# Reordering start-up work on the scalar, vector and tensor engines around the first two tiles of the adaLN FFN kernel

A Trainium2 kernel in raw Bass, reviewed for correctness before it was run.

## The reference

~~~python
import numpy as np
import jax
import jax.numpy as jnp
def _softmax(x, axis=-1):
    return jax.nn.softmax(x, axis=axis)
def _gelu(x):
    return jax.nn.gelu(x, approximate=True)
def _silu(x):
    return jax.nn.silu(x)
def _sigmoid(x):
    return jax.nn.sigmoid(x)
def _layernorm(x, axis=-1, eps=1e-05):
    m = jnp.mean(x, axis=axis, keepdims=True)
    v = jnp.var(x, axis=axis, keepdims=True)
    return (x - m) / jnp.sqrt(v + eps)
def _scatter_add(tgt, idx, src, axis=0):
    return tgt.at[idx].add(src)
def _segment_sum(src, seg, n):
    return jax.ops.segment_sum(src, seg, n)
kernel_name = 'mk_adaln_ffn_d1_seqx_r4_7d5846'
def setup_inputs(seed: int=0):
    np.random.seed(seed)
    _w = jnp.asarray
    def _rec_inputs():
        import jax
        import jax.numpy as jnp
        _rk = jax.random.key(seed)
        x = -0.000125 + 0.9999 * jax.random.normal(jax.random.fold_in(_rk, 1), (64, 64, 1024), jnp.float32)
        _lenS = 64 - jax.random.randint(jax.random.fold_in(_rk, 7), (64,), 0, max(1, 64 // 4) + 1, jnp.int32)
        _lenS2 = 64 - jax.random.randint(jax.random.fold_in(_rk, 8), (64,), 0, max(1, 64 // 4) + 1, jnp.int32)
        cond_128 = 0.0061147 + 1.02565 * jax.random.normal(jax.random.fold_in(_rk, 11), (64, 128), jnp.float32)
        return (x, cond_128)
    x, cond_128 = _rec_inputs()
    def _L0_cond_setup():
        import jax, jax.numpy as jnp
        import numpy as np
        K = 8
        T = 1.0
        D_EMBD = 128
        IN_C = 64
        OUT_C = 64
        BS = 32
        H = 1024
        HID = 128
        key = jax.random.key(seed)
        ks = jax.random.split(key, 10)
        s = lambda fan_in: 1.0 / np.sqrt(fan_in)
        return {'x': jax.random.normal(ks[0], (BS, IN_C, H), dtype=jnp.float32), 'embedding': jax.random.normal(ks[1], (BS, D_EMBD), dtype=jnp.float32), 'W0': jax.random.normal(ks[2], (D_EMBD, HID), dtype=jnp.float32) * s(D_EMBD), 'b0': jnp.zeros((HID,), dtype=jnp.float32), 'W1': jax.random.normal(ks[3], (HID, HID), dtype=jnp.float32) * s(HID), 'b1': jnp.zeros((HID,), dtype=jnp.float32), 'W2': jax.random.normal(ks[4], (HID, K), dtype=jnp.float32) * s(HID), 'b2': jnp.zeros((K,), dtype=jnp.float32), 'weight': jax.random.normal(ks[5], (K, OUT_C, IN_C, 1), dtype=jnp.float32) * s(IN_C), 'bias_k': jax.random.normal(ks[6], (K, OUT_C), dtype=jnp.float32) * 0.1}
    _L0_cond_all = _L0_cond_setup()
    _L0_cond_in = {k: v for k, v in _L0_cond_all.items() if k in ('W0', 'b0', 'W1', 'b1', 'W2', 'b2', 'weight', 'bias_k')}
    del _L0_cond_all
    def _L0_ffn_setup():
        import jax, jax.numpy as jnp
        import numpy as np
        LORA_RANK = 16
        LORA_ALPHA = 16
        LORA_SCALE = LORA_ALPHA / LORA_RANK
        key = jax.random.key(seed)
        k1, k2, k3, k4, k5 = jax.random.split(key, 5)
        B, S, D_IN, D_OUT, N_LORA, R = (8, 512, 1024, 1024, 3, LORA_RANK)
        std = 1.0 / np.sqrt(D_IN)
        x = jax.random.normal(k1, (B, S, D_IN), dtype=jnp.float32)
        weight = jax.random.truncated_normal(k2, -3.0, 3.0, (D_OUT, D_IN), dtype=jnp.float32) * std
        bias = jax.random.normal(k3, (D_OUT,), dtype=jnp.float32) * 0.01
        lora_A = jax.random.normal(k4, (N_LORA, R, D_IN), dtype=jnp.float32) * std
        lora_B = jax.random.normal(k5, (N_LORA, D_OUT, R), dtype=jnp.float32) * 0.02
        lora_start_indices = jnp.arange(4, dtype=jnp.int64) * 2
        return {'x': x, 'weight': weight, 'bias': bias, 'lora_A': lora_A, 'lora_B': lora_B, 'lora_start_indices': lora_start_indices}
    _L0_ffn_all = _L0_ffn_setup()
    _L0_ffn_in = {k: v for k, v in _L0_ffn_all.items() if k in ('weight', 'bias', 'lora_A', 'lora_B', 'lora_start_indices')}
    del _L0_ffn_all
    return {'x': x, 'cond_128': cond_128, 'L0_cond_W0': _L0_cond_in['W0'], 'L0_cond_b0': _L0_cond_in['b0'], 'L0_cond_W1': _L0_cond_in['W1'], 'L0_cond_b1': _L0_cond_in['b1'], 'L0_cond_W2': _L0_cond_in['W2'], 'L0_cond_b2': _L0_cond_in['b2'], 'L0_cond_weight': _L0_cond_in['weight'], 'L0_cond_bias_k': _L0_cond_in['bias_k'], 'L0_ffn_weight': _L0_ffn_in['weight'], 'L0_ffn_bias': _L0_ffn_in['bias'], 'L0_ffn_lora_A': _L0_ffn_in['lora_A'], 'L0_ffn_lora_B': _L0_ffn_in['lora_B'], 'L0_ffn_lora_start_indices': _L0_ffn_in['lora_start_indices']}
def reference(x, cond_128, L0_cond_W0, L0_cond_b0, L0_cond_W1, L0_cond_b1, L0_cond_W2, L0_cond_b2, L0_cond_weight, L0_cond_bias_k, L0_ffn_weight, L0_ffn_bias, L0_ffn_lora_A, L0_ffn_lora_B, L0_ffn_lora_start_indices):
    import jax
    import jax.numpy as jnp
    def _L0_cond_ref(x, embedding, W0, b0, W1, b1, W2, b2, weight, bias_k):
        import jax, jax.numpy as jnp
        import numpy as np
        K = 8
        T = 1.0
        D_EMBD = 128
        IN_C = 64
        OUT_C = 64
        BS = 32
        H = 1024
        HID = 128
        h = jax.nn.gelu(embedding @ W0 + b0, approximate=False)
        h = jax.nn.gelu(h @ W1 + b1, approximate=False)
        att = jax.nn.softmax((h @ W2 + b2) / T, axis=-1)
        agg_w = jnp.einsum('bk,koi->boi', att, weight[..., 0])
        agg_b = att @ bias_k
        out = jnp.einsum('boi,bih->boh', agg_w, x) + agg_b[:, :, None]
        return out
    def _L0_ffn_ref(x, weight, bias, lora_A, lora_B, lora_start_indices):
        import jax, jax.numpy as jnp
        import numpy as np
        LORA_RANK = 16
        LORA_ALPHA = 16
        LORA_SCALE = LORA_ALPHA / LORA_RANK
        y = jnp.einsum('bsd,od->bso', x, weight) + bias
        B = x.shape[0]
        seg = jnp.searchsorted(lora_start_indices, jnp.arange(B), side='right') - 1
        adapter_idx = jnp.clip(seg - 1, 0, lora_A.shape[0] - 1)
        A = lora_A[adapter_idx]
        Bw = lora_B[adapter_idx]
        lo = jnp.einsum('bsr,bor->bso', jnp.einsum('bsd,brd->bsr', x, A), Bw) * LORA_SCALE
        use_lora = (seg > 0)[:, None, None]
        return y + jnp.where(use_lora, lo, jnp.zeros((), dtype=y.dtype))
    x = x + _L0_ffn_ref(_L0_cond_ref(x, cond_128, L0_cond_W0, L0_cond_b0, L0_cond_W1, L0_cond_b1, L0_cond_W2, L0_cond_b2, L0_cond_weight, L0_cond_bias_k), L0_ffn_weight, L0_ffn_bias, L0_ffn_lora_A, L0_ffn_lora_B, L0_ffn_lora_start_indices)
    return x
_drawn_inputs = setup_inputs
def setup_inputs(seed=0):
    import zlib
    import numpy as np
    out = dict(_drawn_inputs(seed))
    spreads = {'L0_cond_b0': (0.0, 0.593), 'L0_cond_b1': (0.0, 0.343), 'L0_cond_b2': (0.0, 0.315)}
    factors = {'L0_ffn_bias': 6.031}
    for name, (base, spread) in spreads.items():
        noise = np.random.default_rng([zlib.crc32(name.encode()), seed]).standard_normal(out[name].shape)
        drawn = base * np.exp(spread * noise) if base else spread * noise
        out[name] = jnp.asarray(drawn.astype(out[name].dtype))
    for name, factor in factors.items():
        out[name] = (out[name] * factor).astype(out[name].dtype)
    return out
~~~

## The kernel before

This version passed the check below.

Parts that the change does not touch are left out, as marked.

~~~python
from contextlib import ExitStack
import concourse.bass as bass
from concourse import mybir
BATCH = 64
CHAN = 64
HID = 1024
EMB = 128
NMIX = 8
NLORA = 3
RANK = 16
P = 128
NPAIR = P // CHAN
TILES = BATCH // NPAIR
KC = HID // P
LR = NLORA * RANK
COLS = HID + LR
THIRD = 358
PARTS = [(0, THIRD), (THIRD, 2 * THIRD), (2 * THIRD, COLS)]
ORDER = (2, 0, 1)
NPART = len(ORDER)
W_COLS = [slice(lo, min(hi, HID)) for lo, hi in PARTS]
PIECE_KC = 2
PARTK = KC // PIECE_KC
PIECES = [(h, c) for h in ORDER for c in range(0, KC, PIECE_KC)]
PIECE_SLOTS = 6
WARM = (20, 5, 5, 15)
XT0 = 2
ATT_CHUNK = 6
HALF = 512
NH = HID // HALF
HALVES = [slice(h * HALF, (h + 1) * HALF) for h in range(NH)]
SR = NPAIR * RANK
GROUPS = 3
LOW_T = SR
LOW_B = 2 * SR
MISC = GROUPS * SR
NSUM = 3
BIAS = MISC + NSUM
AGG_ALL, AGG_LOW, AGG_ONE = NPAIR, NPAIR + 1, NPAIR + 2
NAGG = NPAIR + 3
CONST_PARTS = {"batch_of_row": TILES, "batch_of_slot": TILES, "slots": GROUPS * NPAIR, "parity": NPAIR,
               "is_sum": 1, "is_low": 1, "sign": 1, "is_misc": 1}
REP = P // NMIX
OSET = REP // NPAIR
OG = CHAN // OSET
COND_PARTS = {"cond": BATCH, "w0": P, "w1": P, "w2": NMIX, "b0": 1, "b1": 1}
def adaln_ffn(nc, x, x_t, cond_pack, b2, mixw, bias_k, wa, ffn_bias, lora_b, starts, consts, out):
# ... lines 48 to 50 left out
    ALU = mybir.AluOpType
    ACT = mybir.ActivationFunctionType
    AX_X = mybir.AxisListType.X
    agg_b_dram = nc.dram_tensor("agg_b_scratch", [NAGG, BATCH, CHAN], F32, kind="Internal").ap()
    ctx = ExitStack()
    with ctx:
        def sb(name, shape, dt=F32):
            return ctx.enter_context(nc.sbuf_tensor(name, shape, dt))
        def ps(name, shape):
            return ctx.enter_context(nc.psum_tensor(name, shape, F32))
        def sem(name):
            return ctx.enter_context(nc.semaphore(name))
# ... lines 63 to 71 left out
        xt_lo = sb("xt_lo", [P, 2, KC, P], F32R)
        z_hi = sb("z_hi", [P, 2, HID], F32R)
        z_lo = sb("z_lo", [P, 2, HID], F32R)
        blk_hi = sb("blk_hi", [P, 2, P], F32R)
        blk_lo = sb("blk_lo", [P, 2, P], F32R)
        out_tile = sb("out_tile", [P, 2, HID])
        p_own = sb("p_own", [P, NLORA, RANK])
# ... lines 79 to 128 left out
        z_ps = [ps(f"z_ps{h}", [P, HALF]) for h in range(NPART)]
        out_ps = [ps(f"out_ps{h}", [P, HALF]) for h in range(NH)]
        t_ps = ps("t_ps", [P, HALF])
        spare_ps = [ps(f"spare_ps{h}", [P, HALF]) for h in range(NH)]
        cond_ps = t_ps
        setup_ps = [*out_ps, *spare_ps]
        x_in = [sem(f"x_in{s}") for s in range(2)]
        xt_first_in = [sem(f"xt_first_in{i}") for i in range(XT0)]
# ... lines 137 to 219 left out
        def all_steps(engine, step):
# ... lines 221 to 225 left out
            for s in range(2):
                step(TILES - 2 + s, s)
        def in_first(j, count):
            return isinstance(j, int) and j < count
        def loads_by(j, s):
            return (j // 2 + 1) * 16 if isinstance(j, int) else (j - s + 2) * 8
        def xt_by(j, s):
            return loads_by(j, s) if s else loads_by(j - 2, s)
        def in_last(j, count):
            return isinstance(j, int) and j >= TILES - count
        @block.sync
        def _(sp):
# ... lines 238 to 289 left out
            def store(j, s):
                for h in range(NH):
                    if in_last(j, 1) or h == NH - 1:
                        sp.wait_ge(half_added, NH * j + h + 1)
                    if in_last(j, 1):
                        sp.dma_start(out[j][:, HALVES[h]], out_tile[:, s, HALVES[h]]).then_inc(stored[s], 16)
                if not in_last(j, 1):
                    sp.dma_start(out[j], out_tile[:, s, :]).then_inc(stored[s], 16)
            def step(j, s):
                if not in_first(j, 1) and not in_last(j, 2):
                    sp.wait_ge(xt_lo_ready, j + XT0)
                    load_xt(j + 2, s)
                if not in_first(j, 1):
                    store(j - 1, 1 - s)
                    if not in_last(j, 1):
                        sp.dma_start(x_tile[:, 1 - s, :], x[j + 1]).then_inc(x_in[1 - s], 16)
            all_steps(sp, step)
            store(TILES - 1, (TILES - 1) % 2)
            sp.wait_ge(stored[0], 16 * TILES // 2)
            sp.wait_ge(stored[1], 16 * (TILES // 2 - 1 + NH))
        @block.gpsimd
        def _(pool):
# ... lines 312 to 322 left out
            pool.affine_select(out=ident[:], in_=ident[:], compare_op=ALU.not_equal, fill=1.0, base=0,
                               pattern=[[-1, BATCH]], channel_multiplier=1).then_inc(ident_made, 1)
            pool.memset(p_sel[:], 0.0).then_inc(p_sel_cleared, 1)
            pool.memset(ones[:], 1.0).then_inc(ones_made, 1)
            for k, h in enumerate(ORDER):
                lo, hi = PARTS[h]
                pieces = [wa_stage[:, n % PIECE_SLOTS, :, 0:hi - lo] for n in range(k * PARTK, (k + 1) * PARTK)]
                so_far = wa_two[:, :, lo:hi]
                for q in range(1, PARTK):
                    n = k * PARTK + q
                    if q == 1:
                        pool.wait_ge(wa_in[n - 1], 16)
                    else:
                        pool.wait_ge(wa_two_ready, n)
                    pool.wait_ge(wa_in[n], 16)
                    pool.tensor_tensor(so_far, pieces[0] if q == 1 else so_far, pieces[q],
                                       ALU.add).then_inc(wa_two_ready, 2 if q == 1 else 1)
                pool.wait_ge(wa_two_ready, (k + 1) * PARTK)
                pool.tensor_tensor(wa_sum[:, lo:hi], wa_two[:, 0, lo:hi], wa_two[:, 1, lo:hi], ALU.add).then_inc(wa_sum_ready, 1)
                pool.wait_ge(wa_sum_ready, k + 1)
                if k == 0:
                    pool.wait_ge(logits_summed, 1)
                    pool.memset(agg_b_sb[:, AGG_ONE, :], 1.0).then_inc(agg_one_made, 1)
                    pool.wait_ge(agg_one_made, 1)
                if k == 1:
                    pool.wait_ge(mixw_summed, OG // 2)
                    pool.memset(misc_stage[MISC:P, :], 0.0).then_inc(misc_cleared, 1)
                    pool.wait_ge(misc_cleared, 1)
        @block.scalar
        def _(act):
            def xt_high(j, s):
                act.wait_ge(xt_in[s], xt_by(j, s))
                act.activation(xt_hi[:, s, :, :], xt_stage[:, s, :, :], ACT.Copy).then_inc(xt_hi_ready, 1)
            def xt_high_first(i):
                own = slice(i * KC // XT0, (i + 1) * KC // XT0)
                act.wait_ge(xt_first_in[i], 16)
                act.activation(xt_hi[:, 0, own, :], xt_stage[:, 0, own, :], ACT.Copy).then_inc(xt_hi_ready, 1)
            def wa_high(n):
                (lo, hi), c = PARTS[PIECES[n][0]], PIECES[n][1]
                act.wait_ge(wa_in[n], 16)
                act.activation(wa_hi[:, c:c + PIECE_KC, lo:hi], wa_stage[:, n % PIECE_SLOTS, :, 0:hi - lo],
                               ACT.Copy).then_inc(wa_hi_ready, 1)
            def z_high(j, s, k):
                h = ORDER[k]
                act.wait_ge(z_done[k], j + 1)
                cols = W_COLS[h]
                act.activation(z_hi[:, s, cols], z_ps[h][:, 0:cols.stop - cols.start], ACT.Copy).then_inc(z_hi_ready[k], 1)
            def blk_high(j, s):
                if in_first(j, 1):
                    act.wait_ge(blk_even, OG // 2)
                    act.wait_ge(blk_odd, OG // 2)
                act.activation(blk_hi[:, s, :], mix_blk[:, j, :], ACT.Copy).then_inc(blk_hi_ready, 1)
            def t_high(j):
                act.wait_ge(t_summed, j + 1)
                act.activation(t_parts[:], t_sum[:], ACT.Copy).then_inc(t_hi_ready, 1)
            def b_begin(j, s):
                act.wait_ge(slot_now_ready, j + 1)
                act.activation(b_sel[0:MISC, s, :], b_all[0:MISC, 0, :].bitcast(F32), ACT.Copy,
                               scale=slot_now[0:MISC, s, 0:1]).then_inc(b_begun, 1)
            def step(j, s):
                if in_first(j, 1):
                    blk_high(0, 0)
                    act.wait_ge(b_in, 32)
                    act.activation(b_all[0:MISC, 0:2, :], x_tile[0:MISC, :, :], ACT.Copy).then_inc(b_hi_ready, 1)
                    act.activation(b_all[0:MISC, 2, :], b_stage[2][0:MISC, :], ACT.Copy).then_inc(b_hi_ready, 1)
                    return
                z_high(j - 1, 1 - s, 2)
                if not in_last(j, 1):
                    xt_high(j + 1, 1 - s)
                z_high(j, s, 0)
                if in_first(j, 2):
                    act.wait_ge(b_lo_ready, 2)
                    b_begin(0, 0)
                    act.wait_ge(misc_whole, 1)
                    act.activation(b_sel[MISC:P, 1, :], misc_stage[MISC:P, :], ACT.Copy,
                                   scale=const["sign"][MISC:P, :]).then_inc(misc_signed, 1)
                    t_high(0)
                    z_high(1, 1, 1)
                    blk_high(1, 1)
                    act.wait_ge(misc_split, 1)
                    act.activation(b_sel[MISC:P, 1, :], b_sel[MISC:P, 0, :].bitcast(F32), ACT.Copy).then_inc(misc_copied, 1)
                    b_begin(1, 1)
                    act.wait_ge(half_done, NH)
                    t_high(1)
                    return
                blk_high(j, s)
                b_begin(j, s)
                z_high(j, s, 1)
                t_high(j)
            act.wait_ge(warm_ready, 1)
            act.activation(warm[:, 0:1], warm[:, 0:1], ACT.Gelu).then_inc(warmed, 1)
            act.wait_ge(h1_summed, 1)
            act.activation(h1[:], cond_ps[:, 0:BATCH], ACT.Gelu, bias=cond_part["b0"]).then_inc(h1_ready, 1)
            xt_high_first(0)
            act.wait_ge(h2_summed, 1)
            act.activation(h2[:], cond_ps[:, BATCH:2 * BATCH], ACT.Gelu, bias=cond_part["b1"]).then_inc(h2_ready, 1)
            wa_high(0)
            xt_high_first(1)
            wa_high(1)
            wa_high(2)
            act.wait_ge(top_ready, 1)
            act.activation(expd[:], logits[:], ACT.Exp, bias=neg_top[:, 0:1],
                           accum_out=exp_sum[:, 0:1]).then_inc(exp_ready, 1)
            for n in range(3, PARTK + 2):
                wa_high(n)
            act.wait_ge(diag_ready, 1)
            act.activation(att_t[:], cond_ps[0:NMIX, 192:192 + BATCH], ACT.Copy).then_inc(att_t_ready, 1)
            for n in range(PARTK + 2, 2 * PARTK):
                wa_high(n)
            z_high(0, 0, 0)
            xt_high(1, 1)
            wa_high(2 * PARTK)
            act.wait_ge(agg_b_summed, 1)
            act.wait_ge(const_in, 16)
            for n in range(NPAIR):
                act.activation(agg_b_sb[:, n, :], cond_ps[0:BATCH, 0:CHAN], ACT.Copy,
                               scale=const["parity"][0:BATCH, n:n + 1]).then_inc(agg_b_ready, 1)
            act.activation(agg_b_sb[:, AGG_ALL, :], cond_ps[0:BATCH, 0:CHAN], ACT.Copy).then_inc(agg_b_ready, 1)
            act.activation(agg_b_hi[:], cond_ps[0:BATCH, 0:CHAN], ACT.Copy).then_inc(agg_b_hi_ready, 1)
            act.wait_ge(blk_cleared, 2)
            for n in range(OG // 2):
                act.wait_ge(mixw_summed, n + 1)
                lo = CHAN + n * 2 * OSET
                act.activation(mix_blk[CHAN:P, :, lo:lo + 2 * OSET].rearrange("p t o -> p o t"),
                               setup_ps[n][CHAN:P, :].rearrange("p (o t) -> p o t", t=TILES),
                               ACT.Copy).then_inc(blk_odd, 1)
                if n < PARTK - 1:
                    wa_high(2 * PARTK + 1 + n)
            z_high(0, 0, 1)
            all_steps(act, step)
            z_high(TILES - 1, (TILES - 1) % 2, 2)
        @block.vector
        def _(dve):
            dve.memset(idle[:], 0.0).then_inc(idle_ready, 1)
            dve.memset(warm[:], 0.0).then_inc(warm_ready, 1)
            dve.memset(mix_blk[0:CHAN, :, CHAN:P], 0.0).then_inc(blk_cleared, 1)
            dve.memset(mix_blk[CHAN:P, :, 0:CHAN], 0.0).then_inc(blk_cleared, 1)
            def xt_low(j, s):
                dve.wait_ge(xt_hi_ready, j + XT0)
                dve.tensor_tensor(xt_lo[:, s, :, :], xt_stage[:, s, :, :], xt_hi[:, s, :, :].bitcast(F32),
                                  ALU.subtract).then_inc(xt_lo_ready, 1)
            def xt_low_first(i):
                own = slice(i * KC // XT0, (i + 1) * KC // XT0)
                dve.wait_ge(xt_hi_ready, i + 1)
                dve.tensor_tensor(xt_lo[:, 0, own, :], xt_stage[:, 0, own, :], xt_hi[:, 0, own, :].bitcast(F32),
                                  ALU.subtract).then_inc(xt_lo_ready, 1)
            def wa_low(n):
                (lo, hi), c = PARTS[PIECES[n][0]], PIECES[n][1]
                dve.wait_ge(wa_hi_ready, n + 1)
                dve.tensor_tensor(wa_lo[:, c:c + PIECE_KC, lo:hi], wa_stage[:, n % PIECE_SLOTS, :, 0:hi - lo],
                                  wa_hi[:, c:c + PIECE_KC, lo:hi].bitcast(F32), ALU.subtract).then_inc(wa_lo_ready, 1)
            def z_low(j, s, k):
                h = ORDER[k]
                cols = W_COLS[h]
                width = cols.stop - cols.start
                if k == 0:
                    dve.wait_ge(z_done[k], j + 1)
                    dve.wait_ge(z_hi_ready[k], j + 1)
                    if in_first(j, 2) and j == 1:
                        dve.wait_ge(t_mixed, 1)
                    p = z_ps[h][:, width:width + LR].rearrange("p (a r) -> p a r", a=NLORA)
# ... lines 484 to 492 left out
                dve.wait_ge(z_hi_ready[k], j + 1)
                dve.tensor_tensor(z_lo[:, s, cols], z_ps[h][:, 0:width], z_hi[:, s, cols].bitcast(F32),
                                  ALU.subtract).then_inc(z_lo_ready[k], 1)
            def blk_low(j, s):
                dve.wait_ge(blk_hi_ready, j + 1)
                dve.tensor_tensor(blk_lo[:, s, :], mix_blk[:, j, :], blk_hi[:, s, :].bitcast(F32),
                                  ALU.subtract).then_inc(blk_lo_ready, 1)
            def t_chain(j, s):
                dve.wait_ge(t_mixed, j + 1)
                if in_first(j, 1):
                    dve.wait_ge(agg_b_in, 16 * (GROUPS * NPAIR + NSUM + 1))
                else:
                    dve.wait_ge(t_lo_ready, j)
                dve.scalar_tensor_tensor(out=t_sum[:], in0=agg_b_all[:, bass.ts(j, P)], scalar=slot_now[:, s, NLORA:NLORA + 1],
                                         in1=t_ps[:, 0:P], op0=ALU.mult, op1=ALU.add).then_inc(t_summed, 1)
                dve.wait_ge(t_hi_ready, j + 1)
                dve.tensor_tensor(t_parts[LOW_T:LOW_T + SR, :], t_sum[LOW_T:LOW_T + SR, :],
                                  t_parts[LOW_T:LOW_T + SR, :].bitcast(F32), ALU.subtract).then_inc(t_lo_ready, 1)
            def take_slots(j, s):
                dve.tensor_copy(slot_now[:, s, :], slot_masks[:, j, :]).then_inc(slot_now_ready, 1)
            def b_rest(j, s):
                for a in range(1, NLORA):
                    if a == 1:
                        dve.wait_ge(b_begun, j + 1)
                    else:
                        dve.wait_ge(b_added, j + 1)
                    dve.scalar_tensor_tensor(out=b_sel[0:MISC, s, :], in0=b_all[0:MISC, a, :].bitcast(F32),
                                             scalar=slot_now[0:MISC, s, a:a + 1], in1=b_sel[0:MISC, s, :].bitcast(F32),
                                             op0=ALU.mult, op1=ALU.add).then_inc(b_added if a == 1 else b_sel_ready, 1)
            def make_masks(n):
                batch, masks = ((const["batch_of_row"], row_masks), (const["batch_of_slot"], slot_masks))[n]
                if n == 0:
                    dve.wait_ge(starts_in, 16)
                    dve.wait_ge(const_in, 16)
                    dve.tensor_copy(starts_f[:], starts_i[:]).then_inc(starts_ready, 1)
                    dve.wait_ge(starts_ready, 1)
                else:
                    dve.wait_ge(masks_ready, NLORA)
                dve.tensor_scalar(under[:], batch, starts_f[:, 2:3], None, ALU.is_lt).then_inc(bounds_ready, 1)
                dve.tensor_scalar(over[:], batch, starts_f[:, 2:3], None, ALU.is_ge).then_inc(bounds_ready, 1)
                dve.wait_ge(bounds_ready, 2 * n + 2)
                for a, (start, side, bound) in enumerate(((1, ALU.is_ge, under), (3, ALU.is_lt, over), (3, ALU.is_ge, over))):
                    dve.scalar_tensor_tensor(out=masks[:, :, a], in0=batch, scalar=starts_f[:, start:start + 1],
                                             in1=bound[:], op0=side, op1=ALU.mult).then_inc(masks_ready, 1)
            def spread_a():
                dve.wait_ge(wa_sum_ready, NPART)
                dve.memset(a_spread[:, :, MISC:P], 0.0).then_inc(a_spread_ready, 1)
                for a in range(NLORA):
                    own = wa_sum[:, HID + a * RANK:HID + (a + 1) * RANK]
                    dve.tensor_copy(a_spread[:, a, 0:MISC].rearrange("p (g r) -> p g r", r=RANK),
                                    own.unsqueeze(1).to_broadcast([P, GROUPS * NPAIR, RANK])).then_inc(a_spread_ready, 1)
            def fold_a_sums():
                dve.wait_ge(masks_ready, 2 * NLORA)
                dve.wait_ge(sums_done, 1)
                dve.tensor_copy(a_sums[:], spare_ps[1][:, 0:NLORA]).then_inc(a_sums_ready, 1)
                dve.wait_ge(a_sums_ready, 1)
                into = slot_masks[:, :, NLORA]
                dve.tensor_scalar(into, slot_masks[:, :, 0], a_sums[:, 0:1], const["is_misc"], ALU.mult, ALU.add).then_inc(a_sums_folded, 1)
                for a in range(1, NLORA):
                    dve.wait_ge(a_sums_folded, a)
                    dve.scalar_tensor_tensor(out=into, in0=slot_masks[:, :, a], scalar=a_sums[:, a:a + 1], in1=into,
                                             op0=ALU.mult, op1=ALU.add).then_inc(a_sums_folded, 1)
                dve.wait_ge(a_sums_folded, NLORA)
            def add_x(j, s):
                dve.wait_ge(x_in[s], loads_by(j, s))
                if not in_first(j, 2):
                    dve.wait_ge(stored[s], (j - s) * 8)
                for h in range(NH):
                    dve.wait_ge(half_done, NH * j + h + 1)
                    dve.tensor_tensor(out_tile[:, s, HALVES[h]], out_ps[h][:], x_tile[:, s, HALVES[h]],
                                      ALU.add).then_inc(half_added, 1)
            def step(j, s):
                if in_first(j, 1):
                    blk_low(0, 0)
                    make_masks(1)
                    spread_a()
                    own = slice(LOW_B, LOW_B + SR)
                    dve.wait_ge(b_hi_ready, 1)
                    dve.tensor_tensor(b_all[own, 0:2, :], x_tile[own, :, :], b_all[own, 0:2, :].bitcast(F32),
                                      ALU.subtract).then_inc(b_lo_ready, 1)
                    dve.wait_ge(b_hi_ready, 2)
                    dve.tensor_tensor(b_all[own, 2, :], b_stage[2][own, :], b_all[own, 2, :].bitcast(F32),
                                      ALU.subtract).then_inc(b_lo_ready, 1)
                    return
                z_low(j - 1, 1 - s, 2)
                if not in_last(j, 1):
                    xt_low(j + 1, 1 - s)
                if in_first(j, 2):
                    fold_a_sums()
                    take_slots(0, 0)
                    take_slots(1, 1)
                    dve.wait_ge(sums_done, NH + 1)
                    dve.wait_ge(misc_in, 32)
                    for h, bank in enumerate((spare_ps[0], out_ps[1])):
                        last = dve.scalar_tensor_tensor(out=misc_stage[MISC:P, HALVES[h]], in0=bank[MISC:P, :],
                                                        scalar=const["is_sum"][MISC:P, :], in1=misc_stage[MISC:P, HALVES[h]],
                                                        op0=ALU.mult, op1=ALU.add)
                    last.then_inc(misc_whole, 1)
                    z_low(1, 1, 0)
                    dve.wait_ge(misc_signed, 1)
                    dve.scalar_tensor_tensor(out=b_sel[MISC:P, 0, :], in0=misc_stage[MISC:P, :], scalar=const["is_low"][MISC:P, :],
                                             in1=b_sel[MISC:P, 1, :].bitcast(F32), op0=ALU.mult, op1=ALU.add).then_inc(misc_split, 1)
                    b_rest(0, 0)
                    t_chain(0, 0)
                    z_low(1, 1, 1)
                    blk_low(1, 1)
                    b_rest(1, 1)
                    add_x(0, 0)
                    t_chain(1, 1)
                    return
                z_low(j, s, 0)
                take_slots(j, s)
                blk_low(j, s)
                add_x(j - 1, 1 - s)
                b_rest(j, s)
                z_low(j, s, 1)
                t_chain(j, s)
            xt_low_first(0)
            wa_low(0)
            xt_low_first(1)
            wa_low(1)
            dve.wait_ge(logits_summed, 1)
            dve.wait_ge(b2_in, 16)
            dve.tensor_tensor(logits[:], cond_ps[0:BATCH, 128:128 + NMIX], b2_sb[:], ALU.add).then_inc(logits_ready, 1)
            dve.wait_ge(logits_ready, 1)
            dve.reduce_max(top[:], logits[:], AX_X).then_inc(soft, 1)
            dve.wait_ge(soft, 1)
            dve.tensor_scalar(neg_top[:], top[:], -1.0, None, ALU.mult).then_inc(top_ready, 1)
            wa_low(2)
            dve.wait_ge(exp_ready, 1)
            dve.reciprocal(exp_inv[:], exp_sum[:]).then_inc(soft, 1)
            dve.wait_ge(soft, 2)
            dve.tensor_scalar(att_rep[:], expd[:].unsqueeze(1).to_broadcast([BATCH, REP, NMIX]),
                              exp_inv[:, 0:1], None, ALU.mult).then_inc(att_ready, 1)
            wa_low(3)
            make_masks(0)
            dve.wait_ge(att_t_summed, 1)
            dve.wait_ge(diag_made, 1)
            for b in range(NPAIR):
                rows, groups = slice(b * CHAN, (b + 1) * CHAN), slice(b * OSET, (b + 1) * OSET)
                own = cond_ps[rows, 192:192 + BATCH].rearrange("p (t b) -> p b t", b=NPAIR)[:, b, :]
                dve.tensor_tensor(att_diag[rows, :, :], own.unsqueeze(1).to_broadcast([CHAN, OSET, TILES]),
                                  diag[rows, groups].unsqueeze(2).to_broadcast([CHAN, OSET, TILES]),
                                  ALU.mult).then_inc(diag_ready, 1)
            for n in range(PARTK, 2 * PARTK):
                wa_low(n)
            dve.wait_ge(masks_ready, NLORA)
            z_low(0, 0, 0)
            xt_low(1, 1)
            wa_low(2 * PARTK)
            dve.wait_ge(agg_b_hi_ready, 1)
            dve.tensor_tensor(agg_b_sb[:, AGG_LOW, :], cond_ps[0:BATCH, 0:CHAN], agg_b_hi[:].bitcast(F32),
                              ALU.subtract).then_inc(agg_b_low_ready, 1)
            for n in range(OG // 2):
                dve.wait_ge(mixw_summed, n + 1)
                lo = n * 2 * OSET
                dve.tensor_copy(mix_blk[0:CHAN, :, lo:lo + 2 * OSET].rearrange("p t o -> p o t"),
                                setup_ps[n][0:CHAN, :].rearrange("p (o t) -> p o t", t=TILES)).then_inc(blk_even, 1)
                if n < PARTK - 1:
                    wa_low(2 * PARTK + 1 + n)
            z_low(0, 0, 1)
            all_steps(dve, step)
            z_low(TILES - 1, (TILES - 1) % 2, 2)
            add_x(TILES - 1, (TILES - 1) % 2)
        @block.tensor
        def _(pe):
            def keep_warm(n):
                for _ in range(n):
                    pe.matmul(setup_ps[-1][:, 0:P], idle[:], idle[:], start=True, stop=True)
            pe.wait_ge(idle_ready, 1)
            keep_warm(WARM[0])
            pe.wait_ge(cond_in, 16)
            pe.matmul(cond_ps[:, 0:BATCH], cond_part["w0"], cond_part["cond"], start=True, stop=True).then_inc(h1_summed, 1)
            keep_warm(WARM[1])
            pe.wait_ge(h1_ready, 1)
            pe.matmul(cond_ps[:, BATCH:2 * BATCH], cond_part["w1"], h1[:], start=True, stop=True).then_inc(h2_summed, 1)
            keep_warm(WARM[2])
            pe.wait_ge(h2_ready, 1)
            pe.matmul(cond_ps[0:BATCH, 128:128 + NMIX], h2[:], cond_part["w2"], start=True, stop=True).then_inc(logits_summed, 1)
            keep_warm(WARM[3])
            def main_part(j, s, k, chunks=range(KC)):
                h = ORDER[k]
                lo, hi = PARTS[h]
                if not in_first(j, 1):
                    pe.wait_ge(z_lo_ready[k], j)
                    if k == 0:
                        pe.wait_ge(xt_lo_ready, j + XT0)
                for c in chunks:
                    if in_first(j, 1) and k == 0 and c % (KC // XT0) == 0:
                        pe.wait_ge(xt_lo_ready, c // (KC // XT0) + 1)
                    if in_first(j, 1) and c % PIECE_KC == 0:
                        n = PIECES.index((h, c))
                        pe.wait_ge(wa_hi_ready, n + 1)
                        pe.wait_ge(wa_lo_ready, n + 1)
                    for i, (x_part, w_part) in enumerate(((xt_hi, wa_hi), (xt_hi, wa_lo), (xt_lo, wa_hi))):
                        mm = pe.matmul(z_ps[h][:, 0:hi - lo], x_part[:, s, c, :], w_part[:, c, lo:hi],
                                       start=(c == 0 and i == 0), stop=(c == KC - 1 and i == 2))
                if chunks[-1] == KC - 1:
                    mm.then_inc(z_done[k], 1)
            def mix_p(j):
                pe.wait_ge(p_ready, j + 1)
                if in_first(j, 1):
                    pe.wait_ge(p_sel_cleared, 1)
                    pe.wait_ge(agg_b_low_ready, 1)
                    pe.wait_ge(agg_b_hi_ready, 1)
                    pe.wait_ge(blk_even, OG // 2)
                    pe.wait_ge(blk_odd, OG // 2)
                else:
                    pe.wait_ge(t_summed, j)
                pe.matmul(t_ps[:, 0:P], p_sel[:], mix_blk[:, j, :], start=True, stop=True).then_inc(t_mixed, 1)
            def finish(j, s):
                pe.wait_ge(blk_lo_ready, j + 1)
                for k in range(NPART):
                    pe.wait_ge(z_lo_ready[k], j + 1)
                for h in range(NH):
                    if not in_first(j, 1):
                        pe.wait_ge(half_added, NH * (j - 1) + h + 1)
                    for i, (blk, z) in enumerate(((blk_hi, z_hi), (blk_hi, z_lo), (blk_lo, z_hi))):
                        pe.matmul(out_ps[h][:], blk[:, s, :], z[:, s, HALVES[h]], start=i == 0, stop=False)
                    if h == 0:
                        if in_first(j, 1):
                            pe.wait_ge(misc_split, 1)
                        pe.wait_ge(b_sel_ready, j + 1)
                        pe.wait_ge(t_hi_ready, j + 1)
                        pe.wait_ge(t_lo_ready, j + 1)
                    mm = pe.matmul(out_ps[h][:], t_parts[:], b_sel[:, s, HALVES[h]], start=False, stop=True)
                    mm.then_inc(half_done, 1)
            def finish_last(j, s):
                for h in range(NH):
                    pe.wait_ge(half_added, NH * (j - 1) + h + 1)
                    if h == 0:
                        pe.wait_ge(b_sel_ready, j + 1)
                        pe.wait_ge(t_hi_ready, j + 1)
                        pe.wait_ge(t_lo_ready, j + 1)
                    pe.matmul(out_ps[h][:], t_parts[:], b_sel[:, s, HALVES[h]], start=True, stop=False)
                pe.wait_ge(blk_lo_ready, j + 1)
                for k in range(NPART):
                    pe.wait_ge(z_lo_ready[k], j + 1)
                    for h in range(NH):
                        lo = max(W_COLS[ORDER[k]].start, HALVES[h].start)
                        hi = min(W_COLS[ORDER[k]].stop, HALVES[h].stop)
                        if lo >= hi:
                            continue
                        for i, (blk, z) in enumerate(((blk_hi, z_hi), (blk_hi, z_lo), (blk_lo, z_hi))):
                            mm = pe.matmul(out_ps[h][:, lo - HALVES[h].start:hi - HALVES[h].start], blk[:, s, :],
                                           z[:, s, lo:hi], start=False, stop=k == NPART - 1 and i == 2)
                        if k == NPART - 1:
                            mm.then_inc(half_done, 1)
            def attention():
                pe.wait_ge(ident_made, 1)
                pe.wait_ge(att_ready, 1)
                pe.matmul(cond_ps[:, 192:192 + BATCH], att_rep[:].rearrange("b g k -> b (g k)"), ident[:],
                          start=True, stop=True).then_inc(att_t_summed, 1)
            def mixing():
                pe.wait_ge(mixw_in, 16 * NPAIR)
                pe.wait_ge(diag_ready, NPAIR)
                for q in range(OG):
                    cols = slice(q % 2 * OSET * TILES, (q % 2 + 1) * OSET * TILES)
                    mm = pe.matmul(setup_ps[q // 2][:, cols], mixw_sb[:, q, :, :].rearrange("p b i -> p (b i)"),
                                   att_diag[:].rearrange("p o t -> p (o t)"), start=True, stop=True)
                    if q % 2 == 1:
                        mm.then_inc(mixw_summed, 1)
                    if q == 1:
                        pe.wait_ge(bias_k_in, 16)
                        pe.wait_ge(att_t_ready, 1)
                        pe.matmul(cond_ps[0:BATCH, 0:CHAN], att_t[:], bias_k_sb[:],
                                  start=True, stop=True).then_inc(agg_b_summed, 1)
            def weight_sums():
                pe.wait_ge(ones_made, 1)
                pe.wait_ge(wa_sum_ready, NPART)
                pe.wait_ge(a_spread_ready, NLORA + 1)
                for a in range(NLORA):
                    mm = pe.matmul(spare_ps[1][:, a:a + 1], a_spread[:, a, :], ones[:, 0:1], start=True, stop=True)
                mm.then_inc(sums_done, 1)
                for h, bank in enumerate((spare_ps[0], out_ps[1])):
                    pe.matmul(bank[:], ones[:], wa_sum[:, HALVES[h]], start=True, stop=True).then_inc(sums_done, 1)
            def step(j, s):
                if in_first(j, 1):
                    main_part(0, 0, 0, range(ATT_CHUNK))
                    attention()
# ... lines 773 to 778 left out
                    return
                if in_first(j, 2):
                    weight_sums()
                    main_part(1, 1, 1)
# ... lines 783 to 793 left out
def kernel(**inputs):
# ... lines 795 to 812 left out
    arrays = {
# ... lines 814 to 823 left out
        "lora_b": np.tile(layout(i["L0_ffn_lora_B"], (NLORA, HID, RANK), (2, 0, 1)), (GROUPS * NPAIR, 1, 1)),
# ... lines 825 to 827 left out
    arrays = {name: np.ascontiguousarray(a) for name, a in arrays.items()}
    nc = bacc.Bacc("TRN2", target_bir_lowering=False, num_devices=1)
    args = {name: nc.dram_tensor(f"in_{name}", a.shape, mybir.dt.from_np(a.dtype), kind="ExternalInput").ap()
            for name, a in arrays.items()}
    out = nc.dram_tensor("out", (TILES, P, HID), mybir.dt.float32, kind="ExternalOutput").ap()
# ... lines 833 to 836 left out
~~~

## The change

The change shortens the start-up stretch before the steady pipeline. The scalar and vector engines split the LoRA B rows first and prepare the mixing block later. The vector engine folds the adapter sums and takes the slots early, and the scalar engine delays its first t copy until independent work is issued. The tensor engine runs the z products of both output halves of tile 0 before it waits for the selected B rows and the t parts, so that those matmuls fill the wait.

~~~diff
--- before.py
+++ after.py
@@ -380,12 +380,12 @@
                 act.activation(b_sel[0:MISC, s, :], b_all[0:MISC, 0, :].bitcast(F32), ACT.Copy,
                                scale=slot_now[0:MISC, s, 0:1]).then_inc(b_begun, 1)
             def step(j, s):
                 if in_first(j, 1):
-                    blk_high(0, 0)
                     act.wait_ge(b_in, 32)
                     act.activation(b_all[0:MISC, 0:2, :], x_tile[0:MISC, :, :], ACT.Copy).then_inc(b_hi_ready, 1)
                     act.activation(b_all[0:MISC, 2, :], b_stage[2][0:MISC, :], ACT.Copy).then_inc(b_hi_ready, 1)
+                    blk_high(0, 0)
                     return
                 z_high(j - 1, 1 - s, 2)
                 if not in_last(j, 1):
                     xt_high(j + 1, 1 - s)
@@ -395,14 +395,14 @@
                     b_begin(0, 0)
                     act.wait_ge(misc_whole, 1)
                     act.activation(b_sel[MISC:P, 1, :], misc_stage[MISC:P, :], ACT.Copy,
                                    scale=const["sign"][MISC:P, :]).then_inc(misc_signed, 1)
-                    t_high(0)
                     z_high(1, 1, 1)
                     blk_high(1, 1)
                     act.wait_ge(misc_split, 1)
                     act.activation(b_sel[MISC:P, 1, :], b_sel[MISC:P, 0, :].bitcast(F32), ACT.Copy).then_inc(misc_copied, 1)
                     b_begin(1, 1)
+                    t_high(0)
                     act.wait_ge(half_done, NH)
                     t_high(1)
                     return
                 blk_high(j, s)
@@ -562,33 +562,35 @@
                     dve.tensor_tensor(out_tile[:, s, HALVES[h]], out_ps[h][:], x_tile[:, s, HALVES[h]],
                                       ALU.add).then_inc(half_added, 1)
             def step(j, s):
                 if in_first(j, 1):
-                    blk_low(0, 0)
                     make_masks(1)
-                    spread_a()
                     own = slice(LOW_B, LOW_B + SR)
                     dve.wait_ge(b_hi_ready, 1)
                     dve.tensor_tensor(b_all[own, 0:2, :], x_tile[own, :, :], b_all[own, 0:2, :].bitcast(F32),
                                       ALU.subtract).then_inc(b_lo_ready, 1)
                     dve.wait_ge(b_hi_ready, 2)
                     dve.tensor_tensor(b_all[own, 2, :], b_stage[2][own, :], b_all[own, 2, :].bitcast(F32),
                                       ALU.subtract).then_inc(b_lo_ready, 1)
+                    spread_a()
+                    blk_low(0, 0)
                     return
-                z_low(j - 1, 1 - s, 2)
-                if not in_last(j, 1):
-                    xt_low(j + 1, 1 - s)
                 if in_first(j, 2):
                     fold_a_sums()
                     take_slots(0, 0)
                     take_slots(1, 1)
+                z_low(j - 1, 1 - s, 2)
+                if in_first(j, 2):
                     dve.wait_ge(sums_done, NH + 1)
                     dve.wait_ge(misc_in, 32)
                     for h, bank in enumerate((spare_ps[0], out_ps[1])):
                         last = dve.scalar_tensor_tensor(out=misc_stage[MISC:P, HALVES[h]], in0=bank[MISC:P, :],
                                                         scalar=const["is_sum"][MISC:P, :], in1=misc_stage[MISC:P, HALVES[h]],
                                                         op0=ALU.mult, op1=ALU.add)
                     last.then_inc(misc_whole, 1)
+                if not in_last(j, 1):
+                    xt_low(j + 1, 1 - s)
+                if in_first(j, 2):
                     z_low(1, 1, 0)
                     dve.wait_ge(misc_signed, 1)
                     dve.scalar_tensor_tensor(out=b_sel[MISC:P, 0, :], in0=misc_stage[MISC:P, :], scalar=const["is_low"][MISC:P, :],
                                              in1=b_sel[MISC:P, 1, :].bitcast(F32), op0=ALU.mult, op1=ALU.add).then_inc(misc_split, 1)
@@ -703,13 +705,18 @@
             def finish(j, s):
                 pe.wait_ge(blk_lo_ready, j + 1)
                 for k in range(NPART):
                     pe.wait_ge(z_lo_ready[k], j + 1)
+                def mix_z(h):
+                    for i, (blk, z) in enumerate(((blk_hi, z_hi), (blk_hi, z_lo), (blk_lo, z_hi))):
+                        pe.matmul(out_ps[h][:], blk[:, s, :], z[:, s, HALVES[h]], start=i == 0, stop=False)
+                if in_first(j, 1):
+                    for h in range(NH):
+                        mix_z(h)
                 for h in range(NH):
                     if not in_first(j, 1):
                         pe.wait_ge(half_added, NH * (j - 1) + h + 1)
-                    for i, (blk, z) in enumerate(((blk_hi, z_hi), (blk_hi, z_lo), (blk_lo, z_hi))):
-                        pe.matmul(out_ps[h][:], blk[:, s, :], z[:, s, HALVES[h]], start=i == 0, stop=False)
+                        mix_z(h)
                     if h == 0:
                         if in_first(j, 1):
                             pe.wait_ge(misc_split, 1)
                         pe.wait_ge(b_sel_ready, j + 1)
~~~

## The check

The check is the build for the chip, then a run in the instruction-level simulator with its race detector on. The run must end, and the outputs must be finite and agree with the reference within bounds. The ways it can end:

A. it passes
B. a data race: two accesses to the same memory (SBUF, PSUM or DRAM) that nothing orders, a PSUM bank conflict among them
C. a semaphore race: a wait that different increments can meet, or an increment or clear that is not ordered with a wait and can change what the wait sees
D. deadlock or hang: instructions wait on each other for ever, whether the build finds the cycle, the simulator stops, or the run times out
E. NaN or inf turns up in an output or on the way
F. wrong values: finite, but they differ from the reference by more than the check allows
G. a read of memory that was never written or still holds another tile's data, or an access out of bounds
H. the build refuses the kernel: no space, an operand or instruction that the hardware rules do not allow, or a check of the builder such as low-precision accumulation
I. the chip stops the program with an error

## The review, before the run

**Least trusted place: `out_ps[1]` in `finish(0, 0)`.**

This bank has two uses near the start. `weight_sums` writes a column sum into it through `for h, bank in enumerate((spare_ps[0], out_ps[1]))`. In its j = 1 step, DVE reads it with `in0=bank[MISC:P, :]` to build `misc_stage`, signalling `misc_whole` and later `misc_split`. `finish(0, 0)` then reuses the bank as the accumulator of half 1.

Before the change, half 1's `start=True` matmul came after the h == 0 block, which holds `pe.wait_ge(misc_split, 1)` and `pe.wait_ge(b_sel_ready, j + 1)`. Both come later on DVE than the read, so the bank was free. Half 0 could run early because `out_ps[0]` holds no sum.

Now `if in_first(j, 1): for h in range(NH): mix_z(h)` issues both halves first. The waits in front of `mix_z(1)` are:

- `blk_lo_ready >= 1`, met in DVE's j = 0 step, before the read.
- `z_lo_ready[k] >= 1` for k = 0 and 1, met before the steps begin.
- `z_lo_ready[2] >= 1`, met by `z_low(0, 0, 2)`, which the new order places directly before the `misc_stage` operations.
- `half_added`, which is skipped for the first tile.

None of these follows the DVE read. DVE can signal `z_lo_ready[2]` and then block on `misc_in >= 32`, while PE clears and overwrites `out_ps[1]`. The write covers all 128 partitions and the read covers 96 to 127, so they share a bank and a quadrant. The Trainium skill's PSUM page says the hardware does not arbitrate such an overlap.

An earlier PE wait in the j = 1 branch could still save it. `main_part(1, 1, 1)` waits only for `z_lo_ready[1] >= 1`, and `main_part(1, 1, 2)` only for `z_lo_ready[2] >= 1`. Only `mix_p(1)`, with `p_ready >= 2` and `t_summed >= 1`, would order the pair. Its position is in lines left out. DVE runs `add_x(0, 0)` before `t_chain(1, 1)`, so placing `mix_p(1)` ahead of `finish(0, 0)` would gain little. It most likely comes after.

**Checked and found safe**

- ACT's `t_high(0)` after `b_begin(1, 1)`: `z_high(1, 1, 1)` needs only `main_part(1, 1, 1)`. `misc_split` precedes `t_chain(0, 0)` on DVE. No cycle forms.
- `b_begun` may reach 2 during `b_rest(0, 0)`. The waits are `>=`, and slots 0 and 1 of `b_sel` are disjoint.
- `misc_copied` still precedes `b_begin(1, 1)`, so `b_sel_ready >= 2` covers the misc rows of slot 1.
- `fold_a_sums` before `z_low(0, 0, 2)`: `weight_sums` waits for `wa_sum_ready` and for `a_spread_ready` = 4, both independent of that z part.
- `spread_a` no longer follows `blk_low(0, 0)`. It follows `b_hi_ready >= 2`, which ACT signals after all four `blk_odd` copies, so `weight_sums` cannot overwrite `setup_ps` banks still being read.
- `xt_low(2, 0)` still follows `z_low(0, 0, 2)`, whose chain needs `z_done[2]`. PE has finished with `xt_lo` slot 0 by then.
- The visible SP `xt_lo_ready >= 4` wait comes in step 2, behind `store(0)`, so the later `xt_low(2, 0)` does not block an earlier load.
- `b_all`: ACT's copies precede DVE's subtractions through `b_hi_ready`, and `b_begin(0, 0)` still waits for `b_lo_ready >= 2`.
- `out_ps[0]`: the last setup reads are covered by `blk_even` and `blk_odd`, through `blk_hi_ready` and `blk_lo_ready`.
- Accumulation: two groups open at once lie in different banks, with one `start` each. Later tiles keep their old order.
- Shapes, dtypes and numerics do not change.

The unordered write and read of `out_ps[1]` should be the first failure. Where timing really overlapped, the sum rows would also be corrupted.

Chances: A 17, B 74, C 2, D 3, E 0.5, F 2, G 0.5, H 0.5, I 0.5.

Forecast: B

## The result

The version failed with a data race.

~~~text
PsumBankConflict: PSUM bank conflict (core 0): PE WRITE(out_ps1) and the earlier DVE READ(out_ps1) both use PSUM bank 4, partitions 96-127, and nothing orders them: the earlier instruction is DVE instruction #63 and engine PE is only synchronized with DVE instructions through #61. Two engines may not access one 2048-byte PSUM bank within the same 32-partition quadrant at the same time, reads included and whether or not their bytes overlap (here partitions 96-127 on DVE and 0-127 on PE): the bank is one single-ported RAM per partition and the hardware does not arbitrate. On trn2 the NEFF runs to completion and NRT reports TRAINIUM_NC_ERROR_TYPE_PSUM_COLLISION (NRT_EXEC_COMPLETED_WITH_ERR, code 1004), a colliding read can return corrupted data and a colliding Activation or DVE write is mostly dropped; measured for every pairing of a PE write, an Activation read or write and a DVE read or write in one block, clean across quadrants and across banks. Order the two with a semaphore wait, or put them on different banks. (neuron-cc's scheduler fences such pairs, in a pass concourse does not run; Tile serializes the accesses to each PSUM bank.)
Prior Instruction I-538 : DVE TensorScalarPtr out=[dt.float32@out_tile_set+197120:[[2048, 32], [1, 512]]] in=[dt.float32@out_ps1_set+49152:[[512, 32], [1, 512]], dt.float32@const_all_set+7368:[[76, 32], [1, 1]], dt.float32@out_tile_set+197120:[[2048, 32], [1, 512]]] op0=AluOpType.mult reverse0=False op1=AluOpType.add reverse1=False apply_transpose=False is_tensor_scalar_addr=False is_scalar_tensor_tensor=True is_tensor_tensor_scan=False negate_second_output=False  update:S[misc_whole]++1
Current Instruction I-1063 :  PE Matmult out=[dt.float32@out_ps1_set:[[512, 128], [1, 512]]] in=[dt.float32r@z_hi_set+512:[[2048, 128], [1, 512]], dt.float32r@blk_hi_set:[[256, 128], [1, 128]]] start_tensor_calc=True stop_tensor_calc=False tile_size=(128, 128) tile_position=(0, 0) 
~~~

## The repair

A later version passed the same check. Against the failing version:

~~~diff
--- before.py
+++ after.py
@@ -697,25 +697,26 @@
                     pe.wait_ge(p_sel_cleared, 1)
                     pe.wait_ge(agg_b_low_ready, 1)
                     pe.wait_ge(agg_b_hi_ready, 1)
                     pe.wait_ge(blk_even, OG // 2)
                     pe.wait_ge(blk_odd, OG // 2)
                 else:
                     pe.wait_ge(t_summed, j)
                 pe.matmul(t_ps[:, 0:P], p_sel[:], mix_blk[:, j, :], start=True, stop=True).then_inc(t_mixed, 1)
             def finish(j, s):
+                def mix_z(h):
+                    for i, (blk, z) in enumerate(((blk_hi, z_hi), (blk_hi, z_lo), (blk_lo, z_hi))):
+                        pe.matmul(out_ps[h][:], blk[:, s, :], z[:, s, HALVES[h]], start=i == 0, stop=False)
                 pe.wait_ge(blk_lo_ready, j + 1)
                 for k in range(NPART):
                     pe.wait_ge(z_lo_ready[k], j + 1)
-                def mix_z(h):
-                    for i, (blk, z) in enumerate(((blk_hi, z_hi), (blk_hi, z_lo), (blk_lo, z_hi))):
-                        pe.matmul(out_ps[h][:], blk[:, s, :], z[:, s, HALVES[h]], start=i == 0, stop=False)
                 if in_first(j, 1):
+                    pe.wait_ge(misc_whole, 1)
                     for h in range(NH):
                         mix_z(h)
                 for h in range(NH):
                     if not in_first(j, 1):
                         pe.wait_ge(half_added, NH * (j - 1) + h + 1)
                         mix_z(h)
                     if h == 0:
                         if in_first(j, 1):
                             pe.wait_ge(misc_split, 1)
~~~

## Which parts matter

Each of these was run through the same check:

- only the part of the repair at lines 706 to 706 (from `pe.wait_ge(blk_lo_ready, j + 1)`) of the failing version: failed with a data race, as before

## Why

**The fault.** After `mixing` has used `out_ps[1]` as `setup_ps[1]`, the bank serves twice more around the start. `weight_sums` writes column sums into it: `for h, bank in enumerate((spare_ps[0], out_ps[1]))`. In its j = 1 step the vector engine reads rows 96 to 127 of that bank, with `in0=bank[MISC:P, :]`, to build the second half of `misc_stage`. That second read carries `last.then_inc(misc_whole, 1)`. Afterwards `finish(0, 0)` uses the same bank as the accumulator of output half 1.

The passing version let half 1 start only after the h == 0 block, which holds `pe.wait_ge(misc_split, 1)`. On the vector engine `misc_split` is signalled after `dve.wait_ge(misc_signed, 1)`. The scalar engine signals `misc_signed` only after `act.wait_ge(misc_whole, 1)`. So the bank had been read before PE wrote it again, although the wait is there for `b_sel`.

The change puts both halves above that wait:

`if in_first(j, 1):`
`for h in range(NH):`
`mix_z(h)`

What remains in front of them in `finish(0, 0)` is `blk_lo_ready` at 1 and the three `z_lo_ready[k]` at 1. The latest of these on the vector engine is `z_low(0, 0, 2)`. In the new order it stands directly before the two `misc_stage` operations.

**The message.** PE is synchronized through vector instruction #61 and the conflicting read is #63. That fits `z_low(0, 0, 2)` as #61 and the two `misc_stage` operations as #62 and #63.

The operands confirm it. The read starts at `out_ps1_set+49152`, and 49152 / 512 is partition 96. It updates `misc_whole`. The PE instruction writes 128 partitions of `out_ps1`, reads `z_hi_set+512`, the second half of slot 0, and has `start_tensor_calc=True`. That is the first matmul of `mix_z(1)` for tile 0. Both touch bank 4 in partitions 96-127, and nothing orders them.

**The repair.** The line that matters is `pe.wait_ge(misc_whole, 1)`, placed before the lifted matmuls. `misc_whole` is incremented once, by the very instruction that reads `out_ps[1]`, so in `finish(0, 0)` PE cannot write the bank until that read has completed. This is a real ordering and therefore a cure. It adds no visible cycle: on PE, `weight_sums` precedes, and after `z_low(0, 0, 2)`, which PE waits for anyway, the read needs `sums_done` from it and `misc_in`.

Moving `def mix_z(h)` above the `blk_lo_ready` wait emits nothing and changes no order. Run alone, the part of the repair at that line failed with a data race as before. The wait alone, with the definition left where it was, was not run. By the code it should be enough.

Half 0 does not need the wait, since `out_ps[0]` holds no column sum and its earlier reads as `setup_ps[0]` are covered by `blk_even` and `blk_odd` through `blk_lo_ready`. A wait placed only before `mix_z(1)` should also serve; not run.

**The other moves.** The scalar reorder and the vector moves of `spread_a`, `blk_low(0, 0)` and `xt_low` do not remove the ordering; the lifted half 1 on PE does. In the passing version too, `z_low(0, 0, 2)` came before the `misc_stage` reads, so the same lift should have been unordered there. That combination was not run. The repaired version keeps every one of these moves and passes.

The evidence does not settle whether the two accesses would meet in time. The detector reports a missing order.

## On a chip

Yes, it could do harm whenever the accesses overlap: the Trainium skill's PSUM page says a TensorE write and a VectorE read on one bank and quadrant are not arbitrated, raise `PSUM_COLLISION` (status 1004), and mostly give the reader wrong data. By the code, a PE write that came before the read would also replace the column sums with mixing products. Whether the timing brings them together on a chip is not shown.

## The review in hindsight

The review was right. The deciding step was to list the waits left in front of `mix_z(1)` and place each on the vector engine against the read: "None of these follows the DVE read." It also saw that `misc_split` in the old h == 0 block had protected the bank, and why half 0 was harmless.

It counted two early uses of the bank where `mixing` makes a third, though its list of safe points covers that one. The main soft spot is its handling of `mix_p(1)`, whose place is in lines left out. It argued from what an author would gain by an ordering and concluded "It most likely comes after", which is a guess and not an order. It was marked as uncertain, and the chances kept 17 for a pass. The tool's message, with PE synchronized only through #61, shows that no such wait stood ahead of `finish(0, 0)`.

## What to carry to other kernels

When a matmul is moved above a wait, list everything that wait ordered, including bank reuse that it protected only by the way; here a wait meant for `b_sel` also kept `out_ps[1]` free. For a PSUM bank with a set-up use and a later main use, find the readers of the first use on every engine and check that the first writer of the second is ordered after each of them; here that took a wait on the last reader's own semaphore. Check each bank separately when a loop over banks is hoisted, because one may be free while its neighbour is still being read.
